# A change to a kernel

A Trainium2 kernel in raw Bass. Each change is traced through the code before it is run; then its result is given, and at the end why.

## The inputs

From the reference program:

~~~python
kernel_name = 'mk_conv_preact_d2_conv_nchw192_r2_73b36b'
_drawn_inputs = setup_inputs
def setup_inputs(seed: int=0):
    np.random.seed(seed)
    _w = jnp.asarray
    def _rec_inputs():
        import jax
        import jax.numpy as jnp
        _gk = jax.random.key(seed)
        x = -0.0001836 + 1 * jax.random.normal(jax.random.fold_in(_gk, 1), (4, 96, 128, 128), jnp.float32)
        return x
    x = _rec_inputs()
    def _L0_conv_setup():
        import jax, jax.numpy as jnp
        import numpy as np
        B, C, H, W = (8, 96, 128, 128)
        def _dwconv(x, w, pad):
            return jax.lax.conv_general_dilated(x, w, window_strides=(1, 1), padding=[(pad, pad), (pad, pad)], dimension_numbers=('NCHW', 'OIHW', 'NCHW'), feature_group_count=x.shape[1])
        key = jax.random.key(seed)
        k1, k2, k3, k4, k5 = jax.random.split(key, 5)
        x = jax.random.normal(k1, (B, C, H, W), dtype=jnp.float32)
        w1 = jax.random.normal(k2, (C, 1, 1, 1), dtype=jnp.float32) * 0.1
        w3 = jax.random.normal(k3, (C, 1, 3, 3), dtype=jnp.float32) * 0.1
        w5 = jax.random.normal(k4, (C, 1, 5, 5), dtype=jnp.float32) * 0.1
        alpha = jax.random.normal(k5, (4,), dtype=jnp.float32)
        return {'x': x, 'w1': w1, 'w3': w3, 'w5': w5, 'alpha': alpha}
    _L0_conv_all = _L0_conv_setup()
    _L0_conv_in = {k: v for k, v in _L0_conv_all.items() if k in ('w1', 'w3', 'w5', 'alpha')}
    del _L0_conv_all
    def _L1_conv_setup():
        import jax, jax.numpy as jnp
        import numpy as np
        from jax import lax
        key = jax.random.key(seed)
        k1, k2, k3 = jax.random.split(key, 3)
        B, C, H, W = (16, 96, 64, 64)
        x = jax.random.normal(k1, (B, C, H, W), dtype=jnp.float32)
        fan_in = 9.0
        bound = 1.0 / np.sqrt(fan_in)
        w = jax.random.uniform(k2, (1, 1, 3, 3), jnp.float32, -bound, bound)
        b = jax.random.uniform(k3, (1,), jnp.float32, -bound, bound)
        return {'x': x, 'w': w, 'b': b}
    _L1_conv_all = _L1_conv_setup()
    _L1_conv_in = {k: v for k, v in _L1_conv_all.items() if k in ('w', 'b')}
    del _L1_conv_all
    return {'x': x, 'L0_conv_w1': _L0_conv_in['w1'], 'L0_conv_w3': _L0_conv_in['w3'], 'L0_conv_w5': _L0_conv_in['w5'], 'L0_conv_alpha': _L0_conv_in['alpha'], 'L1_conv_w': _L1_conv_in['w'], 'L1_conv_b': _L1_conv_in['b']}
def setup_inputs(seed=0):
    import zlib
    import numpy as np
    out = dict(_drawn_inputs(seed))
    spreads = {}
    factors = {}
    for name, (base, spread) in spreads.items():
        noise = np.random.default_rng([zlib.crc32(name.encode()), seed]).standard_normal(out[name].shape)
        drawn = base * np.exp(spread * noise) if base else spread * noise
        out[name] = jnp.asarray(drawn.astype(out[name].dtype))
    for name, factor in factors.items():
        out[name] = (out[name] * factor).astype(out[name].dtype)
    return out
~~~

## The kernel

This version passes the check below.

~~~python
import concourse.bass as bass
from concourse import mybir
from contextlib import ExitStack
def preact_conv_stack(nc: bass.Bass, x: bass.AP, w1: bass.AP, w3: bass.AP, w5: bass.AP, alpha: bass.AP,
                      w_b: bass.AP, b_b: bass.AP, out: bass.AP):
    fp32 = mybir.dt.float32
    fp16 = mybir.dt.float16
    i32 = mybir.dt.int32
    ALU = mybir.AluOpType
    ACT = mybir.ActivationFunctionType
    AX = mybir.AxisListType
    NB, C, H, W = x.shape
    GROUPS = 32
    CG = C // GROUPS
    NU = GROUPS
    CH = NB * W
    NX = 4
    K5 = 5
    PAD = K5 // 2
    WP = W + 2 * PAD
    NM = 2 * K5
    TOEP = 2 * H - 1
    NK = C + 1
    GN_EPS = 1e-5
    HALF = CG * W // 2
    G_SCALE = 256.0
    W_SCALE = 2.0 ** 14
    ctx = ExitStack()
    with ctx:
        def sb(name, shape, dt=fp32):
            return ctx.enter_context(nc.sbuf_tensor(name, shape, dt))
        def sem(name):
            return ctx.enter_context(nc.semaphore(name))
        diag_dram = nc.dram_tensor("diag_scratch", [NK, TOEP * NM], fp16, kind="Internal").ap()
        unscale_dram = nc.dram_tensor("unscale_scratch", [NK, 1], fp32, kind="Internal").ap()
        k_w1 = sb("k_w1", [NK, 1])
        k_w3 = sb("k_w3", [NK, 3, 3])
        k_w5 = sb("k_w5", [NK, K5, K5])
        k_alpha = sb("k_alpha", [NK, 4])
        kern = sb("kern", [NK, K5, K5])
        k_mid = sb("k_mid", [NK, 1])
        k_max = sb("k_max", [NK, 1])
        k_min = sb("k_min", [NK, 1])
        k_pow = sb("k_pow", [NK, 1])
        k_inv = sb("k_inv", [NK, 1])
        k_unscale = sb("k_unscale", [NK, 1])
        diag = sb("diag", [NK, TOEP, NM], fp16)
        unscale = sb("unscale", [H, NK])
        bias_b = sb("bias_b", [H, 1])
        ones_mean = sb("ones_mean", [H, H])
        ones_var = sb("ones_var", [H, H])
        eps_t = sb("eps_t", [H, 1])
        warm = sb("warm", [H, 1])
        band3 = sb("band3", [H, H * NM], fp16)
        xt = sb("xt", [H, NX, NB, CG, W])
        band3_raw = sb("band3_raw", [H, H * NM], fp16)
        band_raw = sb("band_raw", [H, 2, CG, H * NM], fp16)
        band5 = sb("band5", [H, 2, CG, H * NM], fp16)
        x1 = sb("x1", [H, 2, NB, CG, W])
        gn_f = [sb(f"gn_f{s}", [H, NB, CG, W]) for s in "XY"]
        gn_hi = [sb(f"gn_hi{s}", [H, 2, NB, CG, WP], fp16) for s in "XY"]
        gn_lo = [sb(f"gn_lo{s}", [H, 2, NB, CG, WP], fp16) for s in "XY"]
        conv_b = sb("conv_b", [H, 2, CG, CH])
        out_t = sb("out_t", [H, 2, CG, CH])
        stats = sb("stats", [H, 2, NB, 6])
        mean = sb("mean", [H, 2 * NB])
        dev = sb("dev", [H, 2 * NB, 2])
        var = sb("var", [H, 2 * NB])
        var_eps = sb("var_eps", [H, 2 * NB])
        std = sb("std", [H, 2 * NB])
        r0 = sb("r0", [H, 2 * NB])
        newton = sb("newton", [H, 2 * NB])
        g_mul = sb("g_mul", [H, 2 * NB])
        g_add = sb("g_add", [H, 2 * NB])
        ps1 = ctx.enter_context(nc.psum_tensor("ps1", [H, CG, CH], fp32))
        ps2 = ctx.enter_context(nc.psum_tensor("ps2", [H, CG, CH], fp32))
        ps_s = ctx.enter_context(nc.psum_tensor("ps_s", [H, CH], fp32))
        k_in = sem("k_in")
        k_rest = sem("k_rest")
        diag_zero = sem("diag_zero")
        k_step = sem("k_step")
        k_first_out = sem("k_first_out")
        k_out = sem("k_out")
        c_in = sem("c_in")
        const_ready = sem("const_ready")
        pads_zero = sem("pads_zero")
        flipped = sem("flipped")
        flip3_done = sem("flip3_done")
        x_first_in = [[sem(f"x_first_in{k}_{b}") for b in range(NB)] for k in range(2)]
        x_in = [sem(f"x_in{r}") for r in range(NX)]
        band_in = [sem(f"band_in{p}") for p in range(2)]
        stored = [sem(f"stored{p}") for p in range(2)]
        conv_done = [sem("conv1_done"), sem("conv2_done")]
        evac1_done = sem("evac1_done")
        stats_done = sem("stats_done")
        mean_done = sem("mean_done")
        dev_done = sem("dev_done")
        var_done = sem("var_done")
        var_read = sem("var_read")
        std_done = sem("std_done")
        norm_step = sem("norm_step")
        affine_ready = sem("affine_ready")
        gn_done = [sem(f"gn_done{s}") for s in "XY"]
        hi_done = [sem(f"hi_done{s}") for s in "XY"]
        lo_done = [sem(f"lo_done{s}") for s in "XY"]
        conv_b_done = sem("conv_b_done")
        out_done = sem("out_done")
        last_x1b_done = sem("last_x1b_done")
        last_out_done = sem("last_out_done")
        X, Y = 0, 1
        NORM_OPS = 8
        WARM_UP = 11
        block = ctx.enter_context(nc.Block())
        LAST = NU - 1
        PEEL = 3
        def over_slots(eng, slot, end):
            for k in range(PEEL):
                slot(k, k % NX)
            with eng.Fori(PEEL, end - NX + 1, NX) as k:
                for j in range(NX):
                    slot(k + j, (PEEL + j) % NX)
            for k in range(end, NU + 1):
                slot(k, k % NX)
        def static(k):
            return isinstance(k, int)
        def landed(n, buffers, r):
            return 16 * CG // buffers * (n - r) + 16 * CG
        def x_landed(n, r):
            return landed(n, NX, r) - (16 * CG if r < 2 else 0)
        def x1_of(n, p):
            return xt[:, LAST % NX, :, :, :] if static(n) and n == LAST else x1[:, p, :, :, :]
        def load_x(eng, k, r, c):
            eng.dma_start(xt[:, r, :, c, :], x[:, bass.ds(CG * k + c, 1), :, :].rearrange("b c h w -> h (b c) w"))\
               .then_inc(x_in[r], 16)
        @block.sync
        def _(sp):
            with nc.allow_non_contiguous_dma(reason="a few small weights"):
                sp.dma_start(k_w1[0:C, :], w1.rearrange("c a h w -> c (a h w)")).then_inc(k_in, 16)
                sp.dma_start(k_w5[0:C, :, :], w5.rearrange("c a h w -> c (a h) w")).then_inc(k_in, 16)
                sp.dma_start(k_w3[C:NK, :, :], w_b.rearrange("c a h w -> c (a h) w")).then_inc(k_in, 16)
                sp.dma_start(bias_b[:, :], b_b.rearrange("(a n) -> a n", a=1).to_broadcast([H, 1])).then_inc(c_in, 16)
            def load_band(k, p, c):
                row = diag_dram[bass.ds(CG * k + c, 1), :]
                sp.dma_start(band_raw[:, p, c, :], bass.AP(row.tensor, row.offset, [[NM, H], [1, H * NM]]))\
                  .then_inc(band_in[p], 16)
            sp.wait_ge(k_step, 12)
            sp.dma_start(diag_dram[0:CG, :], diag[0:CG, :, :].rearrange("k d m -> k (d m)")).then_inc(k_first_out, 16)
            sp.dma_start(diag_dram[CG:NK, :], diag[CG:NK, :, :].rearrange("k d m -> k (d m)")).then_inc(k_out, 16)
            sp.dma_start(unscale_dram[:, :], k_unscale[:, :]).then_inc(k_out, 16)
            sp.wait_ge(k_first_out, 16)
            for c in range(CG):
                load_band(0, 0, c)
            sp.wait_ge(k_out, 32)
            with nc.allow_non_contiguous_dma(reason="one value for each partition and kernel"):
                sp.dma_start(unscale[:, :], unscale_dram.rearrange("k a -> a k").to_broadcast([H, NK])).then_inc(c_in, 16)
            shared = diag_dram[C:NK, :]
            sp.dma_start(band3_raw[:, :], bass.AP(shared.tensor, shared.offset, [[NM, H], [1, H * NM]])).then_inc(c_in, 16)
            for c in range(CG):
                load_x(sp, 2, 2, c)
            for c in range(CG):
                load_band(1, 1, c)
            for c in range(CG):
                load_x(sp, 3, 3, c)
            def slot(k, r):
                p = r % 2
                if not static(k) or k + 2 < NU:
                    for c in range(CG):
                        sp.wait_ge(flipped, CG * k + c + 1)
                        load_band(k + 2, p, c)
                if not static(k) or k + NX < NU:
                    for c in range(CG):
                        sp.wait_ge(evac1_done, CG * k + c + 1)
                        load_x(sp, k + NX, r, c)
                if not static(k) or k > 0:
                    for c in range(CG):
                        if static(k) and k == NU:
                            sp.wait_ge(last_out_done, c + 1)
                        else:
                            sp.wait_ge(out_done, CG * (k - 1) + c + 1)
                        sp.dma_start(out[:, bass.ds(CG * (k - 1) + c, 1), :, :].rearrange("b c h w -> h (b c) w"),
                                     out_t[:, 1 - p, c, :].rearrange("h (b w) -> h b w", b=NB))\
                          .then_inc(stored[1 - p], 16)
            over_slots(sp, slot, NU - 5)
            for p in range(2):
                sp.wait_ge(stored[p], landed(NU - 2 + p, 2, p))
        @block.tensor
        def _(pe):
            def conv(which, k, p, c, taps, part):
                src_hi, src_lo, dst = gn_hi[which], gn_lo[which], (ps1, ps2)[which]
                band = band5[:, p, c, :] if which == X else band3[:, :]
                parts = [(t, m, src_hi) for t in taps for m in (t, K5 + t)] + [(t, t, src_lo) for t in taps]
                for n in range(len(parts))[part]:
                    t, m, src = parts[n]
                    if c == 0 and src is src_lo and t == taps[0]:
                        pe.wait_ge(lo_done[which], k + 1)
                    mm = nc.tensor.matmul(dst[:, c, :], band[:, m::NM], src[:, p, :, c, t:t + W],
                                          start=(n == 0), stop=(n == len(parts) - 1))
                if n == len(parts) - 1:
                    mm.then_inc(conv_done[which], 1)
            def mean_product(q):
                if not static(q) or q > 0:
                    pe.wait_ge(var_read, q)
                pe.wait_ge(stats_done, q + 1)
                nc.tensor.matmul(ps_s[:, 0:4 * NB], ones_mean[:, :],
                                 stats[:, :, :, :].rearrange("h s b (e t) -> h (s b) e t", e=2)[:, :, :, 1],
                                 start=True, stop=True).then_inc(mean_done, 1)
            def var_product(q):
                pe.wait_ge(dev_done, q + 1)
                nc.tensor.matmul(ps_s[:, 0:12 * NB], ones_var[:, :], stats[:, :, :, :].rearrange("h s b t -> h (s b t)"),
                                 start=True, stop=True).then_inc(var_done, 1)
            WHOLE = slice(None)
            def first_conv(k, p, c, part=WHOLE):
                if c == 0:
                    pe.wait_ge(hi_done[X], NB * (k + 1))
                pe.wait_ge(flipped, CG * k + c + 1)
                if not static(k) or k > 0:
                    pe.wait_ge(evac1_done, CG * (k - 1) + c + 1)
                conv(X, k, p, c, range(K5), part)
            def second_conv(k, p, c, part=WHOLE):
                if c == 0:
                    if static(k) and k == 0:
                        pe.wait_ge(flip3_done, 1)
                    pe.wait_ge(hi_done[Y], NB * (k + 1))
                if not static(k) or k > 0:
                    pe.wait_ge(conv_b_done, CG * (k - 1) + c + 1)
                conv(Y, k, p, c, range(1, K5 - 1), part)
            pe.wait_ge(const_ready, 3)
            mean_product(0)
            var_product(0)
            for _ in range(WARM_UP):
                nc.tensor.matmul(ps2[:, 0, 0:H], ones_mean[:, :], ones_mean[:, :], start=True, stop=True)
            pe.wait_ge(pads_zero, 8)
            def step_within_first_conv(k, head):
                p = k % 2
                first_conv(k, p, 0, slice(0, head))
                mean_product(k)
                first_conv(k, p, 0, slice(head, None))
                first_conv(k, p, 1, slice(0, 4))
                var_product(k)
                first_conv(k, p, 1, slice(4, None))
                first_conv(k, p, 2)
            def first_slots():
                for c in range(CG):
                    first_conv(0, 0, c)
                step_within_first_conv(1, 13)
                for c in range(CG):
                    second_conv(0, 0, c)
                step_within_first_conv(2, 14)
                second_conv(1, 1, 0)
                second_conv(1, 1, 1)
                second_conv(1, 1, 2, slice(0, 6))
                mean_product(3)
                second_conv(1, 1, 2, slice(6, None))
                var_product(3)
            def last_slots():
                for c in range(CG):
                    first_conv(LAST - 1, (LAST - 1) % 2, c)
                first_conv(LAST, LAST % 2, 0)
                mean_product(LAST)
                first_conv(LAST, LAST % 2, 1)
                var_product(LAST)
                first_conv(LAST, LAST % 2, 2)
                second_conv(LAST - 2, LAST % 2, 0)
                second_conv(LAST - 2, LAST % 2, 1)
                mean_product(NU)
                second_conv(LAST - 2, LAST % 2, 2)
                var_product(NU)
                for k in (LAST - 1, LAST):
                    for c in range(CG):
                        second_conv(k, k % 2, c)
            def slot(k, r):
                p = r % 2
                if static(k) and k >= LAST - 1:
                    if k == LAST - 1:
                        last_slots()
                    return
                if static(k) and k < PEEL:
                    if k == 0:
                        first_slots()
                    return
                for c in range(CG):
                    first_conv(k, p, c)
                second_conv(k - 1, 1 - p, 0)
                second_conv(k - 1, 1 - p, 1)
                mean_product(k + 1)
                second_conv(k - 1, 1 - p, 2)
                var_product(k + 1)
            over_slots(pe, slot, NU - 5)
        @block.scalar
        def _(act):
            with nc.allow_non_contiguous_dma(reason="a few small weights"):
                act.dma_start(k_w3[0:C, :, :], w3.rearrange("c a h w -> c (a h) w")).then_inc(k_in, 16)
                act.dma_start(k_alpha[0:C, :], alpha.rearrange("(a n) -> a n", a=1).to_broadcast([C, 4])).then_inc(k_in, 16)
            for k in range(2):
                for b in range(NB):
                    act.dma_start(xt[:, k, b, :, :], x[b, CG * k:CG * (k + 1), :, :].rearrange("c h w -> h c w"))\
                       .then_inc(x_first_in[k][b], 16)
            act.wait_ge(const_ready, 3)
            nc.scalar.activation(warm[:, :], eps_t[:, :], ACT.Sqrt)
            def root(q):
                act.wait_ge(norm_step, NORM_OPS * q + 3)
                nc.scalar.activation(std[:, :], var[:, :], ACT.Sqrt, bias=eps_t[:, 0:1]).then_inc(std_done, 1)
            def normalize(s, n, r, q, at, alone=True):
                act.wait_ge(affine_ready, q + 1)
                if alone and (not static(n) or n > 0):
                    act.wait_ge(lo_done[s], n)
                if not static(n) or n > 1:
                    act.wait_ge(conv_done[s], CG * (n - 1))
                for b in range(NB):
                    src = xt[:, r, b, :, :] if s == X else x1_of(n, r)[:, b, :, :]
                    by = dict(bias=g_add[:, at + b:at + b + 1], scale=g_mul[:, at + b:at + b + 1])
                    if alone:
                        nc.scalar.activation(gn_f[s][:, b, :, :], src, ACT.Identity, **by)
                    nc.scalar.activation(gn_hi[s][:, r % 2, b, :, PAD:PAD + W], src,
                                         ACT.Identity, **by).then_inc(hi_done[s], 1)
            root(0)
            normalize(X, 0, 0, 0, 0, alone=False)
            act.wait_ge(c_in, 48)
            def evacuate(k, p, c):
                act.wait_ge(conv_done[Y], CG * k + c + 1)
                if not static(k) or k > 1:
                    act.wait_ge(out_done, CG * (k - 2) + c + 1)
                nc.scalar.activation(conv_b[:, p, c, :], ps2[:, c, :], ACT.Identity, bias=bias_b[:, 0:1],
                                     scale=unscale[:, C:NK]).then_inc(conv_b_done, 1)
            def last_slots():
                root(LAST - 1)
                normalize(X, LAST, LAST % NX, LAST - 1, 0)
                normalize(Y, LAST - 2, LAST % 2, LAST - 1, NB)
                root(LAST)
                normalize(Y, LAST - 1, (LAST - 1) % 2, LAST, NB)
                for c in range(CG):
                    evacuate(LAST - 2, LAST % 2, c)
                root(NU)
                normalize(Y, LAST, LAST % 2, NU, NB, alone=False)
                for c in range(CG):
                    evacuate(LAST - 1, (LAST - 1) % 2, c)
                    act.wait_ge(out_done, CG * (LAST - 2) + c + 1)
                    nc.scalar.activation(conv_b[:, LAST % 2, c, :].rearrange("h (b w) -> h b w", b=NB),
                                         x1_of(LAST, LAST % 2)[:, :, c, :], ACT.Identity,
                                         bias=bias_b[:, 0:1]).then_inc(last_x1b_done, 1)
            def slot(k, r):
                p = r % 2
                if static(k) and k >= LAST - 1:
                    if k == LAST - 1:
                        last_slots()
                    return
                if not static(k) or k > 0:
                    root(k)
                    normalize(Y, k - 1, 1 - p, k, NB, alone=not static(k) or k > 2)
                normalize(X, k + 1, (r + 1) % NX, k, NB if static(k) and k == 0 else 0)
                if not static(k) or k > 0:
                    for c in range(CG):
                        evacuate(k - 1, 1 - p, c)
            over_slots(act, slot, NU - 5)
        @block.vector
        def _(dve):
            for t in (k_w1[C:NK, :], k_w5[C:NK, :, :], k_alpha[C:NK, 0:2], k_alpha[C:NK, 3:4]):
                nc.vector.memset(t, 0.0).then_inc(k_rest, 1)
            nc.vector.memset(k_alpha[C:NK, 2:3], 1.0).then_inc(k_rest, 1)
            nc.vector.memset(ones_mean[:, :], 1.0 / (2 * H)).then_inc(const_ready, 1)
            nc.vector.memset(ones_var[:, :], 1.0 / (2 * H * HALF)).then_inc(const_ready, 1)
            nc.vector.memset(eps_t[:, :], GN_EPS).then_inc(const_ready, 1)
            for s in (X, Y):
                for part in (gn_hi, gn_lo):
                    for at in (0, PAD + W):
                        nc.vector.memset(part[s][:, :, :, :, at:at + PAD].rearrange("h p b c w -> h (p b c) w"), 0.0)\
                          .then_inc(pads_zero, 1)
            def row_stats(at, src):
                for b in range(NB):
                    st = nc.vector.bn_stats(stats[:, at, b, :], src[:, b, :, :].rearrange("h c w -> h (c w)"))
                return st
            def deviations(q):
                halves = stats[:, :, :, :].rearrange("h s b (e t) -> h (s b) e t", e=2)[:, :, :, 1]
                dve.wait_ge(mean_done, q + 1)
                nc.vector.tensor_reduce(mean[:, :], ps_s[:, 0:4 * NB].rearrange("h (b e) -> h b e", e=2),
                                        AX.X, ALU.add).then_inc(norm_step, 1)
                dve.wait_ge(norm_step, NORM_OPS * q + 1)
                nc.vector.tensor_tensor(dev[:, :, :], halves, mean[:, :].unsqueeze(2).to_broadcast([H, 2 * NB, 2]),
                                        ALU.subtract).then_inc(norm_step, 1)
                dve.wait_ge(norm_step, NORM_OPS * q + 2)
                nc.vector.scalar_tensor_tensor(out=halves, in0=dev[:, :, :], scalar=float(HALF), in1=dev[:, :, :],
                                               op0=ALU.mult, op1=ALU.mult).then_inc(dev_done, 1)
            def affine(q):
                dve.wait_ge(var_done, q + 1)
                sums = ps_s[:, 0:12 * NB].rearrange("h (b e t) -> h b e t", e=2, t=3)[:, :, :, 1:3]
                nc.vector.tensor_reduce(var[:, :], sums, AX.XY, ALU.add).then_inc(norm_step, 1)
                dve.wait_ge(norm_step, NORM_OPS * q + 3)
                nc.vector.tensor_scalar(var_eps[:, :], var[:, :], GN_EPS, None, ALU.add).then_inc(var_read, 1)
                dve.wait_ge(std_done, q + 1)
                nc.vector.reciprocal(r0[:, :], std[:, :]).then_inc(norm_step, 1)
                dve.wait_ge(norm_step, NORM_OPS * q + 4)
                nc.vector.tensor_tensor(newton[:, :], r0[:, :], r0[:, :], ALU.mult).then_inc(norm_step, 1)
                dve.wait_ge(norm_step, NORM_OPS * q + 5)
                nc.vector.tensor_tensor(newton[:, :], newton[:, :], var_eps[:, :], ALU.mult).then_inc(norm_step, 1)
                dve.wait_ge(norm_step, NORM_OPS * q + 6)
                nc.vector.tensor_scalar(newton[:, :], newton[:, :], -0.5 * G_SCALE, 1.5 * G_SCALE,
                                        ALU.mult, ALU.add).then_inc(norm_step, 1)
                dve.wait_ge(norm_step, NORM_OPS * q + 7)
                if not static(q) or q > 0:
                    dve.wait_ge(hi_done[X], NB * (min(q + 1, NU) if static(q) else q + 1))
                if not static(q) or q > 1:
                    dve.wait_ge(hi_done[Y], NB * (q - 1))
                nc.vector.tensor_tensor(g_mul[:, :], newton[:, :], r0[:, :], ALU.mult).then_inc(norm_step, 1)
                dve.wait_ge(norm_step, NORM_OPS * q + 8)
                nc.vector.scalar_tensor_tensor(out=g_add[:, :], in0=mean[:, :], scalar=-1.0, in1=g_mul[:, :],
                                               op0=ALU.mult, op1=ALU.mult).then_inc(affine_ready, 1)
            def low_part(s, n, p):
                dve.wait_ge(hi_done[s], NB * (n + 1))
                if not static(n) or n > 1:
                    dve.wait_ge(conv_done[s], CG * (n - 1))
                nc.vector.tensor_tensor(gn_lo[s][:, p, :, :, PAD:PAD + W].rearrange("h b c w -> h (b c) w"),
                                        gn_f[s][:, :, :, :].rearrange("h b c w -> h (b c) w"),
                                        gn_hi[s][:, p, :, :, PAD:PAD + W].rearrange("h b c w -> h (b c) w"),
                                        ALU.subtract).then_inc(lo_done[s], 1)
            def gn_batches(s, n, q, at):
                dve.wait_ge(affine_ready, q + 1)
                src = xt[:, n % NX, :, :, :] if s == X else x1_of(n, n % 2)
                for b in range(NB):
                    nc.vector.tensor_scalar(gn_f[s][:, b, :, :], src[:, b, :, :], g_mul[:, at + b:at + b + 1],
                                            g_add[:, at + b:at + b + 1], ALU.mult, ALU.add).then_inc(gn_done[s], 1)
            def low_batches(s, n, turn):
                for b in range(NB):
                    dve.wait_ge(gn_done[s], NB * turn + b + 1)
                    dve.wait_ge(hi_done[s], NB * n + b + 1)
                    lo = nc.vector.tensor_tensor(gn_lo[s][:, n % 2, b, :, PAD:PAD + W], gn_f[s][:, b, :, :],
                                                 gn_hi[s][:, n % 2, b, :, PAD:PAD + W], ALU.subtract)
                lo.then_inc(lo_done[s], 1)
            def in_order(dst, src):
                return nc.vector.tensor_copy(dst.bitcast(i32).rearrange("h (o m) -> h o m", m=NM // 2),
                                             src.bitcast(i32).rearrange("h (o m) -> h o m", m=NM // 2)[:, ::-1, :])
            def in_order_unit(k, p):
                dve.wait_ge(band_in[p], landed(k, 2, p))
                for c in range(CG):
                    if not static(k) or k > 1:
                        dve.wait_ge(conv_done[X], CG * (k - 2) + c + 1)
                    in_order(band5[:, p, c, :], band_raw[:, p, c, :]).then_inc(flipped, 1)
            def evacuate(k, r, c):
                dve.wait_ge(conv_done[X], CG * k + c + 1)
                if not static(k) or 1 < k < LAST:
                    dve.wait_ge(out_done, CG * (k - 2) + c + 1)
                nc.vector.scalar_tensor_tensor(
                    out=x1_of(k, r % 2)[:, :, c, :], in0=ps1[:, c, :].rearrange("h (b w) -> h b w", b=NB),
                    scalar=unscale[:, bass.ds(CG * k + c, 1)], in1=xt[:, r, :, c, :],
                    op0=ALU.mult, op1=ALU.add).then_inc(evac1_done, 1)
            def first_stats(k, b):
                dve.wait_ge(x_first_in[k][b], 16)
                return nc.vector.bn_stats(stats[:, k, b, :], xt[:, k, b, :, :].rearrange("h c w -> h (c w)"))
            dve.wait_ge(k_in, 80)
            dve.wait_ge(k_rest, 5)
            nc.vector.tensor_scalar(kern[:, :, :], k_w5[:, :, :], k_alpha[:, 3:4], None, ALU.mult).then_inc(k_step, 1)
            nc.vector.scalar_tensor_tensor(out=k_mid[:, :], in0=k_w1[:, :], scalar=k_alpha[:, 1:2], in1=k_alpha[:, 0:1],
                                           op0=ALU.mult, op1=ALU.add).then_inc(k_step, 1)
            dve.wait_ge(k_step, 2)
            nc.vector.scalar_tensor_tensor(out=kern[:, 1:4, 1:4], in0=k_w3[:, :, :], scalar=k_alpha[:, 2:3],
                                           in1=kern[:, 1:4, 1:4], op0=ALU.mult, op1=ALU.add).then_inc(k_step, 1)
            dve.wait_ge(k_step, 3)
            nc.vector.tensor_tensor(kern[:, 2, 2:3], kern[:, 2, 2:3], k_mid[:, :], ALU.add).then_inc(k_step, 1)
            dve.wait_ge(k_step, 4)
            nc.vector.tensor_reduce(k_max[:, :], kern[:, :, :], AX.XY, ALU.max)
            nc.vector.tensor_reduce(k_min[:, :], kern[:, :, :], AX.XY, ALU.min).then_inc(k_step, 1)
            dve.wait_ge(k_step, 5)
            nc.vector.scalar_tensor_tensor(out=k_pow[:, :], in0=k_min[:, :], scalar=-1.0, in1=k_max[:, :],
                                           op0=ALU.mult, op1=ALU.max).then_inc(k_step, 1)
            dve.wait_ge(k_step, 6)
            nc.vector.tensor_scalar(k_pow[:, :], k_pow[:, :], 2.0 ** -100, None, ALU.max).then_inc(k_step, 1)
            dve.wait_ge(k_step, 7)
            nc.vector.tensor_scalar(k_pow[:, :].bitcast(i32), k_pow[:, :].bitcast(i32), 0x7F800000, None,
                                    ALU.bitwise_and).then_inc(k_step, 1)
            dve.wait_ge(k_step, 8)
            nc.vector.reciprocal(k_inv[:, :], k_pow[:, :])
            nc.vector.tensor_scalar(k_unscale[:, :], k_pow[:, :], 1.0 / (W_SCALE * G_SCALE), None, ALU.mult)\
              .then_inc(k_step, 1)
            dve.wait_ge(k_step, 9)
            nc.vector.tensor_scalar(kern[:, :, :], kern[:, :, :], k_inv[:, 0:1], W_SCALE, ALU.mult, ALU.mult)\
              .then_inc(k_step, 1)
            first_stats(0, 0)
            dve.wait_ge(k_step, 10)
            dve.wait_ge(diag_zero, 1)
            mid = diag[:, H - 1 - PAD:H + PAD, :]
            nc.vector.tensor_copy(mid[:, :, 0:K5], kern[:, :, :]).then_inc(k_step, 1)
            first_stats(0, 1)
            dve.wait_ge(k_step, 11)
            nc.vector.tensor_tensor(mid[:, :, K5:NM], kern[:, :, :], mid[:, :, 0:K5], ALU.subtract).then_inc(k_step, 1)
            for k, b in ((0, 2), (0, 3), (1, 0), (1, 1), (1, 2), (1, 3)):
                st = first_stats(k, b)
            st.then_inc(stats_done, 1)
            deviations(0)
            affine(0)
            gn_batches(X, 0, 0, 0)
            in_order_unit(0, 0)
            low_batches(X, 0, 0)
            dve.wait_ge(c_in, 48)
            in_order(band3[:, :], band3_raw[:, :]).then_inc(flip3_done, 1)
            def x_stats(k, r):
                dve.wait_ge(x_in[r], x_landed(k, r))
                dve.wait_ge(var_done, k - 1)
                row_stats(X, xt[:, r, :, :, :])
            def x1_stats(k, p):
                dve.wait_ge(evac1_done, CG * (k + 1))
                row_stats(Y, x1_of(k, p)).then_inc(stats_done, 1)
            def first_slots():
                x_stats(2, 2)
                evacuate(0, 0, 0)
                in_order_unit(1, 1)
                evacuate(0, 0, 1)
                low_part(X, 1, 1)
                evacuate(0, 0, 2)
                x1_stats(0, 0)
                deviations(1)
                evacuate(1, 1, 0)
                affine(1)
                gn_batches(Y, 0, 1, NB)
                evacuate(1, 1, 1)
                low_batches(Y, 0, 0)
                evacuate(1, 1, 2)
                in_order_unit(2, 0)
                x_stats(3, 3)
                low_part(X, 2, 0)
                x1_stats(1, 1)
                in_order_unit(3, 1)
                deviations(2)
                evacuate(2, 2, 0)
                affine(2)
                gn_batches(Y, 1, 2, NB)
                evacuate(2, 2, 1)
                low_batches(Y, 1, 1)
                evacuate(2, 2, 2)
                x_stats(4, 0)
                x1_stats(2, 0)
                deviations(3)
                low_part(X, 3, 1)
            def last_slots():
                affine(LAST - 1)
                evacuate(LAST - 1, (LAST - 1) % NX, 0)
                in_order_unit(LAST, LAST % 2)
                evacuate(LAST - 1, (LAST - 1) % NX, 1)
                low_part(X, LAST, LAST % 2)
                evacuate(LAST - 1, (LAST - 1) % NX, 2)
                x1_stats(LAST - 1, (LAST - 1) % 2)
                deviations(LAST)
                low_part(Y, LAST - 2, LAST % 2)
                evacuate(LAST, LAST % NX, 0)
                affine(LAST)
                evacuate(LAST, LAST % NX, 1)
                evacuate(LAST, LAST % NX, 2)
                x1_stats(LAST, LAST % 2)
                deviations(NU)
                low_part(Y, LAST - 1, (LAST - 1) % 2)
                affine(NU)
                gn_batches(Y, LAST, NU, NB)
                low_batches(Y, LAST, 2)
                for c in range(CG):
                    dve.wait_ge(conv_done[Y], CG * LAST + c + 1)
                    dve.wait_ge(last_x1b_done, c + 1)
                    if c == 0:
                        dve.wait_ge(stored[LAST % 2], landed(LAST - 2, 2, LAST % 2))
                    nc.vector.scalar_tensor_tensor(out=out_t[:, LAST % 2, c, :], in0=ps2[:, c, :],
                                                   scalar=unscale[:, C:NK], in1=conv_b[:, LAST % 2, c, :],
                                                   op0=ALU.mult, op1=ALU.add).then_inc(last_out_done, 1)
            def slot(k, r):
                p = r % 2
                if static(k) and k < PEEL:
                    if k == 0:
                        first_slots()
                    return
                if static(k) and k >= LAST - 1:
                    if k == LAST - 1:
                        last_slots()
                    return
                affine(k)
                x_stats(k + 2, (r + 2) % NX)
                evacuate(k, r, 0)
                in_order_unit(k + 1, 1 - p)
                low_part(Y, k - 1, 1 - p)
                evacuate(k, r, 1)
                evacuate(k, r, 2)
                x1_stats(k, p)
                low_part(X, k + 1, 1 - p)
                deviations(k + 1)
            over_slots(dve, slot, NU - 5)
        @block.gpsimd
        def _(pool):
            nc.gpsimd.memset(diag[:, :, :], 0.0).then_inc(diag_zero, 1)
            def residual_sum(k, p):
                for c in range(CG):
                    pool.wait_ge(conv_b_done, CG * k + c + 1)
                    if c == 0 and (not static(k) or k > 1):
                        pool.wait_ge(stored[p], landed(k - 2, 2, p))
                    nc.gpsimd.tensor_tensor(out_t[:, p, c, :].rearrange("h (b w) -> h b w", b=NB), x1[:, p, :, c, :],
                                            conv_b[:, p, c, :].rearrange("h (b w) -> h b w", b=NB),
                                            ALU.add).then_inc(out_done, 1)
            residual_sum(0, 0)
            residual_sum(1, 1)
            with pool.Fori(2, LAST - 1, 2) as k:
                residual_sum(k, 0)
                residual_sum(k + 1, 1)
            residual_sum(LAST - 1, 0)
_INS = ["x", "L0_conv_w1", "L0_conv_w3", "L0_conv_w5", "L0_conv_alpha", "L1_conv_w", "L1_conv_b"]
def kernel(**inputs):
    import numpy as _np
    import concourse.bacc as _bacc
    from concourse import mybir as _mybir
    from concourse.bass_utils import run_bass_kernel_spmd as _run
    nc = _bacc.Bacc("TRN2", target_bir_lowering=False, num_devices=1)
    arrays, args = {}, []
    for name in _INS:
        a = _np.ascontiguousarray(inputs[name])
        arrays[f"in_{name}_dram"] = a
        args.append(nc.dram_tensor(f"in_{name}_dram", a.shape, _mybir.dt.from_np(a.dtype), kind="ExternalInput").ap())
    args.append(nc.dram_tensor("out_0_dram", inputs["x"].shape, _mybir.dt.float32, kind="ExternalOutput").ap())
    preact_conv_stack(nc, *args)
    r = _run(nc, [arrays], core_ids=[0])
    return r.results[0]["out_0_dram"]
~~~

## The check

Each version is built for the chip and then run in the instruction-level simulator with its race detector on. The run must end, and the outputs must be finite and agree with the reference within bounds. A version can fail by a data race, a semaphore race, a deadlock, NaN or inf, wrong values, a read of memory that it has not written, or a refusal by the build. The simulator fills memory that was never written with NaN and refuses most reads of bytes that still belong to an earlier tile. The race detector takes semaphore waits and drains, with what follows from them, as order. Queue order serves between TensorE's matmuls and transposes, except in the row-tile case below; on another engine it does not order a compute instruction's write after an earlier compute instruction's read, whatever the distance. It also counts as data races, when nothing orders them, two engines on one PSUM bank and 32-partition quadrant, reads included; two matmuls from different row tiles of one tiling mode into one bank and quadrant; and two Pool instructions in which different Q7 cores both read or both write the same 16 partitions, the cores being counted from each operand's start partition. A wait on an engine's compute instruction covers its earlier compute instructions. Most reads of SBUF or PSUM bytes last written under another tensor's name are refused, padding included.

## Change 1, to the kernel above

~~~diff
--- before.py
+++ after.py
@@ -90,6 +90,7 @@
         x_in = [sem(f"x_in{r}") for r in range(NX)]
         band_in = [sem(f"band_in{p}") for p in range(2)]
         stored = [sem(f"stored{p}") for p in range(2)]
+        tile_done = [sem("tile1_done"), sem("tile2_done")]
         conv_done = [sem("conv1_done"), sem("conv2_done")]
         evac1_done = sem("evac1_done")
         stats_done = sem("stats_done")
@@ -185,18 +186,29 @@
                 sp.wait_ge(stored[p], landed(NU - 2 + p, 2, p))
         @block.tensor
         def _(pe):
-            def conv(which, k, p, c, taps, part):
+            HH = H // 2
+            UPPER, LOWER = (0, 2, 1), (1, 0, 2)
+            def conv(which, k, p, step, taps, part):
                 src_hi, src_lo, dst = gn_hi[which], gn_lo[which], (ps1, ps2)[which]
-                band = band5[:, p, c, :] if which == X else band3[:, :]
                 parts = [(t, m, src_hi) for t in taps for m in (t, K5 + t)] + [(t, t, src_lo) for t in taps]
                 for n in range(len(parts))[part]:
                     t, m, src = parts[n]
-                    if c == 0 and src is src_lo and t == taps[0]:
+                    if step == 0 and src is src_lo and t == taps[0]:
                         pe.wait_ge(lo_done[which], k + 1)
-                    mm = nc.tensor.matmul(dst[:, c, :], band[:, m::NM], src[:, p, :, c, t:t + W],
-                                          start=(n == 0), stop=(n == len(parts) - 1))
-                if n == len(parts) - 1:
-                    mm.then_inc(conv_done[which], 1)
+                    if n == 0 and step > 0:
+                        pe.wait_ge(tile_done[which], 3 * k + 1 + step)
+                    for rows, c in ((slice(0, HH), UPPER[step]), (slice(HH, H), LOWER[step])):
+                        band = (band5[rows, p, c, :] if which == X else band3[rows, :]).rearrange("h (o m) -> h o m", m=NM)
+                        closes = n == len(parts) - 1
+                        for o in (0, HH):
+                            first = n == 0 and ((rows.start, step) in ((0, 0), (HH, 0), (0, 1)))
+                            mm = nc.tensor.matmul(dst[o:o + HH, c, :], band[:, o:o + HH, m],
+                                                  src[rows, p, :, c, t:t + W], start=first,
+                                                  stop=closes and (rows.start, step) in ((HH, 1), (0, 2), (HH, 2)))
+                        if n == len(parts) - 1 and (step == 0 or (step == 1 and rows.start == 0)):
+                            mm.then_inc(tile_done[which], 1)
+                if n == len(parts) - 1 and step > 0:
+                    mm.then_inc(conv_done[which], step)
             def mean_product(q):
                 if not static(q) or q > 0:
                     pe.wait_ge(var_read, q)
@@ -210,19 +222,19 @@
                                  start=True, stop=True).then_inc(var_done, 1)
             WHOLE = slice(None)
             def first_conv(k, p, c, part=WHOLE):
-                if c == 0:
+                if c == 0 and part.start in (None, 0):
                     pe.wait_ge(hi_done[X], NB * (k + 1))
-                pe.wait_ge(flipped, CG * k + c + 1)
-                if not static(k) or k > 0:
-                    pe.wait_ge(evac1_done, CG * (k - 1) + c + 1)
+                    pe.wait_ge(flipped, CG * k + CG)
+                    if not static(k) or k > 0:
+                        pe.wait_ge(evac1_done, CG * k)
                 conv(X, k, p, c, range(K5), part)
             def second_conv(k, p, c, part=WHOLE):
                 if c == 0:
                     if static(k) and k == 0:
                         pe.wait_ge(flip3_done, 1)
                     pe.wait_ge(hi_done[Y], NB * (k + 1))
-                if not static(k) or k > 0:
-                    pe.wait_ge(conv_b_done, CG * (k - 1) + c + 1)
+                    if not static(k) or k > 0:
+                        pe.wait_ge(conv_b_done, CG * k)
                 conv(Y, k, p, c, range(1, K5 - 1), part)
             pe.wait_ge(const_ready, 3)
             mean_product(0)
@@ -285,7 +297,8 @@
                 mean_product(k + 1)
                 second_conv(k - 1, 1 - p, 2)
                 var_product(k + 1)
-            over_slots(pe, slot, NU - 5)
+            for k in range(NU + 1):
+                slot(k, k % NX)
         @block.scalar
         def _(act):
             with nc.allow_non_contiguous_dma(reason="a few small weights"):
~~~

### Trace

1. Diff hunks in order.
   - Hunk 1 adds semaphores `tile_done[0..1]`.
   - Hunk 2 rewrites `conv`. Each 128-row product becomes four 64x64 products: rows 0:64 and 64:128 of `band5`/`band3` and `gn_hi`/`gn_lo`, into partitions 0:64 and 64:128 of the `ps1`/`ps2` banks picked by `UPPER`/`LOWER`. It also changes `start`, `stop` and the `conv_done` increments.
   - Hunk 3 moves the `flipped`, `evac1_done` and `conv_b_done` waits to step 0, each for a whole unit.
   - Hunk 4 unrolls the PE loop, 33 static slots.

2. Banks. CH = 4*128 = 512 fp32 = 2 KiB, so each `dst[:, c, :]` is one bank. `UPPER = (0, 2, 1)` and `LOWER = (1, 0, 2)` give:
   - step 0: upper on bank 0, lower on bank 1
   - step 1: upper on 2, lower on 0
   - step 2: upper on 1, lower on 2

   Within a step the two row tiles never share a bank. Every c meets both row halves once, so the contraction over 128 rows is complete. The upper half takes `band5[0:64, p, c]` with `src[0:64, ..., c]`, and the lower half likewise, so the operands match.

3. Do row tiles meet in one bank across steps? The Trainium skill's PSUM page says that two TensorE writes from different row tiles of one tiling mode into one bank and quadrant collide, and the check gives them no queue order. Bank 0 goes upper (step 0) to lower (step 1), bank 2 upper (step 1) to lower (step 2), bank 1 lower (step 0) to upper (step 2). The guard is `pe.wait_ge(tile_done[which], 3 * k + 1 + step)` at n == 0. Increments per unit are two at step 0 (upper, then lower) and one at step 1 (upper).
   - k=0: step 1 waits 2, reached only when both step 0 tiles end. Step 2 waits 3, the upper tile of step 1.
   - k=15: 47 and 48, after a base of 45.
   - k=31: 95 and 96, after a base of 93.

   Each wait needs every increment issued so far, so no later one can meet it early. The increment sits on the o=64 product, and the wait covers the earlier o=0 one. Nothing is left open inside a unit.

4. Across units, step 0 of unit k writes bank 0 with the upper tile, where the lower tile wrote last, and bank 1 with the lower tile, where the upper wrote last. `pe.wait_ge(evac1_done, CG * k)` demands all three evacuations of unit k-1, and each follows `conv_done`. For Y, `conv_b_done >= CG * k` does the same through ScalarE. Steps 1 and 2 drop their own waits, but the step 0 wait already covers banks 1 and 2.

5. Warm-up products write `ps2[:, 0, 0:H]` with full 128 rows. Could Y unit 0's row tiles be unordered with them? PE has by then passed the X unit 0 waits on `tile_done`, whose increments come from products issued after the warm-up. That orders all eleven.

6. Does `conv_done` tell the truth? `mm.then_inc(conv_done[which], step)` adds 1 at step 1 on the last lower product: total 3k+1, and bank 0 has both halves. Step 2 adds 2: total 3k+3, with banks 1 and 2 finished. The reader of c=1 waits for 3k+2, met only by the jump to 3k+3. At k=31 the values are 94 and 96. VectorE or ScalarE may read bank 0 during step 2, when PE writes only banks 1 and 2. So no reader meets a writer in one bank.

7. Is an increment of 2 legal on a matmul? The overview lists compute semaphores "by 1", while the Bass rule reads that they can increment by 1. `then_inc` takes a count as argument, and the printed lines do not show a builder limit. This stays the one unproved point. No product gets two increments: at step 1 the upper product carries `tile_done` and the lower one `conv_done`.

8. Flags. `first` is true for upper step 0 (bank 0), lower step 0 (bank 1) and upper step 1 (bank 2), each bank's first writer, and for both o. The skill's PSUM page gives a zero region of the bank times the quadrants written. So o=0 clears quadrants 0-1 and o=64 clears 2-3, neither hurting the other. Later tiles have no start and add. `stop` is at lower step 1 (bank 0), upper step 2 (bank 1) and lower step 2 (bank 2), the last writers. The sum has the same terms in another fp32 order.

9. Operands. `band5[rows, p, c, :]` is [64, 1280] and rearranges to [64, 128, 10]. `[:, o:o+64, m]` is [64, 64] with step 10, the same elements as `m::NM`. The moving operand is [64, 4, 128], N = 512. Starts at 0 and 64 fit the tile positions that the tensor-engine page allows, and the 64x64 size is one it names. fp16 into fp32 PSUM is unchanged.

10. Buffer reuse. `in_order_unit` overwrites `band5[:, p, c]` after `conv_done[X] >= CG*(k-2)+c+1`. Band 0 is last read at lower step 1, exactly where the count becomes 3(k-2)+1. Bands 1 and 2 need the jump. `gn_hi` and `gn_lo` writers wait for `CG * (n - 1)`, whole units. The lo wait at step 0, n=10 (X) or n=6 (Y), covers all c because `lo_done` counts whole units.

11. Split parts. `first_conv(1, 1, 0, slice(0, 13))` starts at 0 and waits; `slice(13, None)` skips the waits, already passed. n=14 falls in the second piece and gives `tile_done` there. Step 1's `slice(0, 4)` holds n=0, so its wait and start occur once. Y step 2's `slice(0, 6)` also holds n=0. The mean and var products between them use `ps_s`, a fourth kind of bank outside both accumulators.

12. Deadlock at the start? PE unit 1 needs `flipped` 6, `evac1_done` 3, `lo_done[X]` 2. VectorE's `first_slots` gives evacuations of 0, `in_order_unit(1, 1)` and `low_part(X, 1, 1)` before `deviations(1)`, which waits for `mean_product(1)`. Its next `evacuate(1, 1, 0)` wants 4, now at the end of step 1. PE reaches that after `var_product(1)`, which needs only `dev_done` 2, already issued. Unit 2 needs `flipped` 9 and `evac1_done` 6, both before `deviations(2)`. No cycle.

13. Middle trip k=15: `first_conv` wants `flipped` 48, `evac1_done` 45 and `lo_done[X]` 16, all from VectorE slot 14. `second_conv(14)` wants `conv_b_done` 42, from ScalarE slot 14's `evacuate(13)`, and `lo_done[Y]` 15, which VectorE issues after only `evacuate(15, ..., 0)`, i.e. `conv_done` 46 from step 1. That is met.

14. End. `first_conv(31, 0)` needs `evac1_done` 93 and `flipped` 96, before `deviations(31)`. `second_conv(30)` needs `conv_b_done` 90, which ScalarE gives after `normalize(Y, 30)`. `second_conv(31)` needs 93; the three `evacuate(30, c)` are interleaved only with waits on `out_done` of unit 29, which Pool produces independently. VectorE's last reads wait for 94 and 96. It drains.

15. Unrolling. k=0 runs `first_slots`, 1 and 2 return, 3..29 run the body, 30 runs `last_slots`, 31 and 32 return. Units 0..31 occur once in each convolution. The other engines keep their own loops, tied only by semaphores.

16. Weighing. The riskiest new access is the lower row tile adding into bank 0 at step 1 after the upper one, closed by the `3 * k + 1 + step` wait. The remaining doubt is the build's view of the increment of 2 and of 64x64 tiles. The forecast is a pass.

Verdict before the run: it passes the check (chance of passing: 84 in 100).

### Result

The version passed the check. It also gave the right result on a Trainium2 chip.

## Why change 1 passed

A near version failed with a data race:

~~~text
PsumBankConflict: PSUM bank conflict (core 0): PE WRITE(ps1) and the earlier PE WRITE(ps1) both use PSUM bank 0, partitions 0-31, and nothing orders them: the earlier instruction is PE instruction #70 and engine PE is only synchronized with PE instructions through #2. PSUM collision: two Tensor Engine matmuls from different row tiles (stationary operands at SBUF partitions 0 and 64, tiling mode 64x64) write the same PSUM bank quadrant (partitions 0-63 and 0-63) without ordering. The PE array runs different row tiles of one tiling mode concurrently; on trn2 this is NRT error 1004 (PSUM_COLLISION) at 4 or more fp32 columns per matmul and silently wrong sums at 1-2 columns.
[cut]
~~~

From that version to this one:

~~~diff
--- before.py
+++ after.py
@@ -91,4 +91,5 @@
         band_in = [sem(f"band_in{p}") for p in range(2)]
         stored = [sem(f"stored{p}") for p in range(2)]
+        tile_done = [sem("tile1_done"), sem("tile2_done")]
         conv_done = [sem("conv1_done"), sem("conv2_done")]
         evac1_done = sem("evac1_done")
@@ -195,4 +196,6 @@
                     if step == 0 and src is src_lo and t == taps[0]:
                         pe.wait_ge(lo_done[which], k + 1)
+                    if n == 0 and step > 0:
+                        pe.wait_ge(tile_done[which], 3 * k + 1 + step)
                     for rows, c in ((slice(0, HH), UPPER[step]), (slice(HH, H), LOWER[step])):
                         band = (band5[rows, p, c, :] if which == X else band3[rows, :]).rearrange("h (o m) -> h o m", m=NM)
@@ -203,4 +206,6 @@
                                                   src[rows, p, :, c, t:t + W], start=first,
                                                   stop=closes and (rows.start, step) in ((HH, 1), (0, 2), (HH, 2)))
+                        if n == len(parts) - 1 and (step == 0 or (step == 1 and rows.start == 0)):
+                            mm.then_inc(tile_done[which], 1)
                 if n == len(parts) - 1 and step > 0:
                     mm.then_inc(conv_done[which], step)
@@ -293,5 +298,6 @@
                 second_conv(k - 1, 1 - p, 2)
                 var_product(k + 1)
-            over_slots(pe, slot, NU - 5)
+            for k in range(NU + 1):
+                slot(k, k % NX)
         @block.scalar
         def _(act):
~~~

The easiest place to break is a PSUM bank passing from one row tile to the other inside a unit. With `UPPER, LOWER = (0, 2, 1), (1, 0, 2)`, bank 0 goes from the upper tile at step 0 to the lower tile at step 1, and banks 1 and 2 change tiles at step 2.

The Trainium skill's PSUM page says that different row tiles may not write one bank at once and that software must synchronise them. The check adds that queue order does not serve across row tiles of one tiling mode in one bank and quadrant.

The near version had the same rotation without `tile_done`. Its message names two PE writes to `ps1`, bank 0, with stationary operands at partitions 0 and 64 in mode 64x64, and says PE was synchronised with itself only through #2. The pair is likely the upper tile of step 0 and the lower tile of step 1 in X unit 0.

Here `pe.wait_ge(tile_done[which], 3 * k + 1 + step)` closes it. Step 0 gives two increments and the upper tile of step 1 one, so the waits are 3k+2 and 3k+3, each the full count issued so far. Between units, `evac1_done` or `conv_b_done` at `CG * k` orders the next writers. Only a bank's first tile has `start`, so the second one adds.

The trace in hindsight. The forecast was right, and step 3 decided it by the real cause; steps 2, 4 and 8 complete it. Step 14 has two slips that do not touch the outcome. It says the three `evacuate(30, c)` are "interleaved only with waits on `out_done`", but that loop also issues an activation into `conv_b` that increments `last_x1b_done`. It says the last reads "wait for 94 and 96"; they wait for 94, 95 and 96. Step 9 credits the 64x64 size to the tensor-engine page, but among the printed pages it is the advanced-details page that names it; the tensor-engine page gives only 32-aligned positions. Step 11 calls `ps_s` "a fourth kind of bank", but it is the third PSUM tensor beside `ps1` and `ps2`. The other counts hold when recounted. Step 7 left open whether a matmul may increment by 2; the result shows that the build, the simulator and the chip accepted it, and the 64x64 tiles of step 9 too. A version with the new waits inside the old `over_slots` loop was not run.

To carry over. When a matmul is split into row tiles, list for each PSUM bank and quadrant which row tile writes it at each step, and require a completion wait or an explicit drain wherever the tile changes within one tiling mode, because TensorE queue order does not cover that handover. Count the increments issued before each such wait.
